# A change to a kernel

A Trainium2 kernel in raw Bass. Each change is traced through the code before it is run; then its result is given, and at the end why.

## The inputs

The reference program's inputs, by name, type and shape:

~~~text
x: float32 [16, 512, 128]
adj: float32 [512, 512]
L0_gnn_node_vec1: float32 [512, 10]
L0_gnn_node_vec2: float32 [10, 512]
L0_gnn_W: float32 [896, 128]
L0_gnn_b: float32 [128]
L1_gnn_W1: float32 [256, 128]
L1_gnn_b1: float32 [256]
L1_gnn_g1: float32 [256]
L1_gnn_be1: float32 [256]
L1_gnn_W2: float32 [128, 256]
L1_gnn_b2: float32 [128]
L1_gnn_g2: float32 [128]
L1_gnn_be2: float32 [128]
L2_gnn_Wg0: float32 [128, 128]
L2_gnn_bg0: float32 [128]
L2_gnn_Wg1: float32 [128, 128]
L2_gnn_bg1: float32 [128]
L2_gnn_Wih: float32 [4, 512, 128]
L2_gnn_Whh: float32 [4, 512, 128]
L2_gnn_bih: float32 [4, 512]
L2_gnn_bhh: float32 [4, 512]
L3_gnn_alpha_train: float32 [512]
L3_gnn_w: float32 [128, 128]
L3_gnn_d: float32 [128]
L3_gnn_fc_in_w: float32 [128, 128]
L3_gnn_fc_in_b: float32 [128]
~~~

## The kernel

This version passes the check below. Parts that the changes do not touch are left out, as marked.

~~~python
from contextlib import ExitStack
from math import comb
import concourse.bass as bass
from concourse import mybir
F32 = mybir.dt.float32
F32R = mybir.dt.float32r
ALU = mybir.AluOpType
ACT = mybir.ActivationFunctionType
AX_X = mybir.AxisListType.X
P = 128
B = 16
N = 512
D = 128
NT = N // P
HID = 256
HT = HID // P
# ... lines 17 to 21 left out
EPS = 1e-5
# ... lines 23 to 26 left out
def need(eng, sem, value):
    if isinstance(value, int) and value <= 0:
        return
    eng.wait_ge(sem, value)
class Chain:
    def __init__(self, eng, sem):
        self.eng, self.sem, self.base, self.n = eng, sem, 0, 0
    def link(self, ins):
        self.n += 1
        ins.then_inc(self.sem, 1)
        self.eng.wait_ge(self.sem, self.base + self.n)
def f32(ap):
    return ap.bitcast(F32)
def program(nc, x_t, adj_n, adj_t, nv1_t, nv2, l0_w, l0_b, w1_t, bn1, w2_t, bn2, wg, bg0, bg1,
# ... lines 41 to 43 left out
    x2_dram = nc.dram_tensor("x2_spill", (B, P, N), F32, kind="Internal").ap()
    with ExitStack() as whole:
        def sem(name):
            return whole.enter_context(nc.semaphore(name))
        def sb(name, shape, dt=F32):
            return whole.enter_context(nc.sbuf_tensor(name, shape, dt))
        exponent = whole.enter_context(nc.sbuf_tensor("exponent", [P, 8], F32))
        psum = whole.enter_context(nc.psum_tensor("psum", [P, 8, 512], F32))
        banks = [psum[:, i, :] for i in range(8)]
        ident = whole.enter_context(nc.sbuf_tensor("ident", [P, P], F32))
        scale2 = whole.enter_context(nc.sbuf_tensor("scale2", [P, 1], F32))
# ... lines 55 to 61 left out
        row_sums = sb("row_sums", [P, NT])
# ... lines 63 to 67 left out
        xt, x1 = sb("xt", [P, 2, N]), sb("x1", [P, 2, NT, D])
# ... lines 69 to 71 left out
        first_half(nc, sem, psum, banks, ident, exponent, scale2, shift2, x_t, adj_n, adj_t, nv1_t, nv2, l0_w, l0_b,
                   w1_t, bn1, w2_t, bn2, eye, wg, wih_t, whh_t, bih, bhh, adj_h, adj_l, wih_h, wih_l, whh_h, whh_l,
                   wg_h, wg_l, gate_bias, row_sums, x1_dram, o2_dram, raw, xt, x1, small, small_in, steps)
        second_half(nc, sem, psum, wg_parts, banks, ident, exponent, scale2, shift2, adj_h, adj_l, wih_h, wih_l, whh_h, whh_l,
                    wg_h, wg_l, gate_bias, row_sums, x1_dram, o2_dram, x2_dram, raw, xt, x1, small, steps, out)
class Roots:
    def __init__(self, asked, rooted, exponent):
        self.asked, self.rooted, self.exponent, self.base, self.n = asked, rooted, exponent, 0, 0
    def ask(self, dve, ins):
        self.n += 1
        ins.then_inc(self.asked, 1)
        dve.wait_ge(self.rooted, self.base + self.n)
    def answer(self, nc, pool, ap):
        self.n += 1
        pool.wait_ge(self.asked, self.base + self.n)
        nc.gpsimd.tensor_tensor(ap, ap, self.exponent[:, 0:ap.shape[-1]], ALU.pow).then_inc(self.rooted, 1)
def moments(nc, chain, stats, mv, tiles):
    even, odd = stats[:, 0:tiles, 0:3], stats[:, 0:tiles, 3:6]
    nc.vector.tensor_tensor(mv[:, 0, :], even[:, :, 1], odd[:, :, 1], ALU.add)
    nc.vector.tensor_tensor(mv[:, 1, :], even[:, :, 1], odd[:, :, 1], ALU.subtract)
    chain.link(nc.vector.tensor_tensor(mv[:, 2, :], even[:, :, 2], odd[:, :, 2], ALU.add))
    nc.vector.tensor_scalar(mv[:, 0, :], mv[:, 0, :], 0.5, None, ALU.mult)
    nc.vector.tensor_scalar(mv[:, 2, :], mv[:, 2, :], 1.0 / D, EPS, ALU.mult, ALU.add)
    chain.link(nc.vector.scalar_tensor_tensor(out=mv[:, 1, :], in0=mv[:, 1, :], scalar=0.25, in1=mv[:, 1, :],
                                              op0=ALU.mult, op1=ALU.mult))
class Norm:
    def __init__(self, sb, name, tiles):
        self.tiles = tiles
        self.stats, self.mv = sb(name + "_stats", [P, tiles, 6]), sb(name + "_mv", [P, 3, tiles])
        self.rstd, self.shift = sb(name + "_rstd", [P, tiles]), sb(name + "_shift", [P, tiles])
PAIRED = B // 2
# ... lines 103 to 107 left out
def first_half(nc, sem, psum, banks, ident, exponent, scale2, shift2, x_t, adj_n, adj_t, nv1_t, nv2, l0_w, l0_b,
               w1_t, bn1, w2_t, bn2, eye, wg, wih_t, whh_t, bih, bhh, adj_h, adj_l, wih_h, wih_l, whh_h, whh_l,
               wg_h, wg_l, gate_bias, row_sums, x1_dram, o2_dram, raw, xt, x1, small, small_in, steps):
    RANK = nv2.shape[0]
    with ExitStack() as ctx:
        def sb(name, shape, dt=F32):
            return ctx.enter_context(nc.sbuf_tensor(name, shape, dt))
        adjn = sb("adjn", [P, NT, N])
# ... lines 116 to 120 left out
        x1h, x1l = (shared[:, 1, 2 * i:2 * i + 2, :].rearrange("p i (t d) -> p i t d", d=D) for i in range(2))
        ahat_h, ahat_l = shared[:, 2, :, :], shared[:, 3, :, :]
        w1h, w1l = sb("w1h", [P, HID], F32R), sb("w1l", [P, HID], F32R)
        w2 = sb("w2", [P, HT, D])
        bias0 = sb("bias0", [1, D])
        bias_rows, wgs = (rows_bc[:, 2 * i * D:2 * (i + 1) * D].rearrange("p (k d) -> p k d", d=D) for i in range(2))
        bihs, bhhs = sb("bihs", [P, SKIPS, 4]), sb("bhhs", [P, SKIPS, 4])
        bn1s, bn2s = sb("bn1s", [P, 3, HT]), sb("bn2s", [P, 3])
        ones = sb("ones", [P, P])
        coef = sb("coef", [P, 4, NT])
        deg = sb("deg", [P, 4, NT])
        dinv = sb("dinv", [P, NT])
        smax = sb("smax", [P, 4, NT])
        mix = sb("mix", [P, 2, 2, NT, D])
        aggh, aggl = sb("aggh", [P, 2, N], F32R), sb("aggl", [P, 2, N], F32R)
        z = sb("z", [P, HT, B, N])
        nv1s, nv2s = z[0:RANK, 0, 0, :], z[0:RANK, 0, 1, :]
        diag, squares = (z[:, 1, i, :].rearrange("p (t d) -> p t d", d=P) for i in range(2))
# ... lines 139 to 145 left out
        zstats = sb("zstats", [P, HT, B, 6])
        stats, mv = sb("stats", [P, 2 * NT, 6]), sb("mv", [P, 3, 2 * NT])
        rstd, shift = sb("rstd", [P, 2 * NT]), sb("shift", [P, 2 * NT])
        zmv, sc1, sh1 = sb("zmv", [P, HT, 2]), sb("sc1", [P, HT]), sb("sh1", [P, HT])
        act1 = adjn[:].rearrange("p (q h) n -> p q h n", q=2)
        o2 = xt
        ostats, omv = sb("ostats", [P, B, 6]), sb("omv", [P, 2])
        spare = mix[:].rearrange("p q i t d -> p (q i t d)")
# ... lines 154 to 157 left out
        asked, rooted = sem("asked"), sem("rooted")
        exponent_ready, ones_ready = sem("exponent_ready"), sem("ones_ready")
        c_adjn, c_adjt, c_w, c_nv, c_rest, c_again = (sem(k) for k in ("c_adjn", "c_adjt", "c_w", "c_nv", "c_rest", "c_again"))
        c_small, c_an = sem("c_small"), sem("c_an")
        dve1, pe_setup = sem("dve1"), sem("pe_setup")
        logits_ready, max_ready, exp_ready = sem("logits_ready"), sem("max_ready"), sem("exp_ready")
        diag_ready, columns_summed = sem("diag_ready"), sem("columns_summed")
        wmix_ready, wmix_hi, dinv_spread, dinv_squared, ahat_scaled, ahat_ready, ahat_hi, ahat_lo = (
            sem(k) for k in ("wmix_ready", "wmix_hi", "dinv_spread", "dinv_squared", "ahat_scaled", "ahat_ready", "ahat_hi", "ahat_lo"))
        w1_hi, w1_lo, kept_hi, kept_lo = sem("w1_hi"), sem("w1_lo"), sem("kept_hi"), sem("kept_lo")
        weights_ready, bias_spread, bias_ready = sem("weights_ready"), sem("bias_spread"), sem("bias_ready")
        xt_loaded, xt_hi, xt_lo = [sem("xt_loaded0"), sem("xt_loaded1")], sem("xt_hi"), sem("xt_lo")
        prod_done, scaled, mixed, biased = sem("prod_done"), sem("scaled"), sem("mixed"), sem("biased")
        shift_ready = sem("shift_ready")
        x1_ready, x1_hi, x1_lo, x1_stored = sem("x1_ready"), sem("x1_hi"), sem("x1_lo"), [sem("x1_stored0"), sem("x1_stored1")]
# ... lines 173 to 179 stand in the diff
        nat_hi, nat_lo, at_hi, sums_spread = sem("nat_hi"), sem("nat_lo"), sem("at_hi"), sem("sums_spread")
        AGG = banks[6:8]
        def z_banks(q, i):
            return banks[6:8] if q < PAIRED - 2 else banks[2 * i:2 * i + 2]
        KEPT = ([(adj_h[:, t, :], adj_l[:, t, :], adjt[:, t, :]) for t in range(NT)]
                + [(wih_h[:, k, :], wih_l[:, k, :], adjn[:, k, :]) for k in range(SKIPS)]
                + [(whh_h[:, k, :], whh_l[:, k, :], logits[:, k, :]) for k in range(SKIPS - 1)]
                + [(wg_h[:], wg_l[:], wgs[:])])
        def kept_in(q):
            return range(2 * (q - 2), 2 * (q - 1)) if 2 <= q < PAIRED else range(0)
# ... lines 190 to 195 left out
        def tile(ap, i):
            return ap[:, i * P:(i + 1) * P]
        def stores_before(b, par):
            return 8 * (b - par)
        def phase_a(slot):
            for q in range(PAIRED + 2):
                slot(q, q < PAIRED, q + 1 < PAIRED, 1 <= q <= PAIRED, q >= 2)
        @block.sync
        def _(sp):
# ... lines 205 to 208 left out
            sp.dma_start(adjn[:], adj_n).then_inc(c_adjn, 16)
            for dst, src in ((w1raw, w1_t), (w2[:], w2_t), (bn1s[:], bn1), (bn2s[:], bn2), (wgs[:], wg), (bihs[:], bih), (bhhs[:], bhh)):
                sp.dma_start(dst, src).then_inc(c_rest, 16)
            def slot(q, now, more, one, two):
# ... lines 213 to 220 left out
                if one and now:
                    for i in range(2):
                        sp.wait_ge(x1_ready, 2 * q - 1 + i)
                        sp.dma_start(x1_dram[2 * q - 2 + i], x1[:, i, :, :].rearrange("p t d -> p (t d)")).then_inc(x1_stored[i], 16)
                if q == 1:
                    sp.wait_ge(columns_summed, 1)
                    for dst, src in ((adjn[:], wih_t), (logits[:, 0:SKIPS - 1, :], whh_t)):
                        sp.dma_start(dst, src).then_inc(c_again, 16)
            phase_a(slot)
            def spill(b, par):
                sp.wait_ge(o2_kept, b + 1)
                sp.dma_start(o2_dram[b], o2[:, par, :]).then_inc(o2_stored[par], 16)
            sp.wait_ge(kept_lo, len(KEPT))
            sp.dma_start(logits, adj_n).then_inc(c_an, 16)
            for b in range(B - 2):
                spill(b, b % 2)
            for par in range(2):
                sp.wait_ge(x1_stored[par], 16 * (B // 2 - 1))
                sp.wait_ge(o2_stored[par], 16 * (B // 2 - 1))
# ... lines 240 to 242 left out
        def _(pool):
            roots = Roots(asked, rooted, exponent)
            nc.gpsimd.memset(exponent[:], -0.5).then_inc(exponent_ready, 1)
            pool.wait_ge(exponent_ready, 1)
            def split_x(q, i):
                pool.wait_ge(xt_hi, 2 * q + i + 1)
                nc.gpsimd.tensor_tensor(xtl[:, i, :], xt[:, i, :], f32(xth[:, i, :]), ALU.subtract).then_inc(xt_lo, 1)
            def add_bias(q, t):
                pool.wait_ge(mixed, NT * q + t + 1)
                m = mix[:, q % 2, :, t, :]
                nc.gpsimd.tensor_tensor(m, m, bias_rows[:], ALU.add).then_inc(biased, 1)
            def split_x1(q, i):
                pool.wait_ge(x1_hi, 2 * q + i + 1)
                nc.gpsimd.tensor_tensor(x1l[:, i, :, :], x1[:, i, :, :], f32(x1h[:, i, :, :]), ALU.subtract).then_inc(x1_lo, 1)
            def square_dinv():
                pool.wait_ge(dinv_spread, 1)
                nc.gpsimd.tensor_tensor(squares, diag, diag, ALU.mult).then_inc(dinv_squared, 1)
            def low_ahat(t):
                pool.wait_ge(ahat_hi, t + 1)
                nc.gpsimd.tensor_tensor(ahat_l[:, t, :], ahat[:, t, :], f32(ahat_h[:, t, :]), ALU.subtract).then_inc(ahat_lo, 1)
            def low_w1():
                pool.wait_ge(w1_hi, 1)
                nc.gpsimd.tensor_tensor(w1l[:], w1raw, f32(w1h[:]), ALU.subtract).then_inc(w1_lo, 1)
            def slot(q, now, more, one, two):
                if q == 1:
                    low_ahat(0)
                    low_ahat(1)
                for t in range(2):
                    if now:
# ... lines 272 to 278 stand in the diff
                if now:
# ... lines 280 to 291 stand in the diff
                    roots.answer(nc, pool, rstd[:])
                if q == PAIRED:
                    nc.gpsimd.tensor_tensor(gate_bias[:], bihs[:], bhhs[:], ALU.add)
            for i in range(2):
                split_x(0, i)
            pool.wait_ge(c_adjt, 16)
            for t in range(NT):
                ins = nc.gpsimd.tensor_tensor(diag[:, t, :], tile(adjt[:, t, :], t), ident[:], ALU.mult)
            ins.then_inc(diag_ready, 1)
            pool.wait_ge(bias_ready, 1)
            phase_a(slot)
            def spread_diagonal(v, column):
                for t in range(NT):
                    ins = nc.gpsimd.tensor_scalar(diags[v][:, t, :], ident[:], column[:, t:t + 1], None, ALU.mult)
                ins.then_inc(cols_ready, 1)
            def less_identity():
                pool.wait_ge(c_an, 16)
                pool.wait_ge(kept_lo, len(KEPT))
                for t in range(NT):
                    nc.gpsimd.tensor_tensor(tile(at[:, t, :], t), tile(at[:, t, :], t), ident[:], ALU.subtract)
                    ins = nc.gpsimd.tensor_tensor(tile(an[:, t, :], t), tile(an[:, t, :], t), ident[:], ALU.subtract)
# ... lines 313 to 317 left out
            def low_t(t):
                pool.wait_ge(at_hi, t + 1)
                nc.gpsimd.tensor_tensor(at_l[:, t, :], at[:, t, :], f32(at_h[:, t, :]), ALU.subtract)
# ... lines 321 to 323 left out
            pool.wait_ge(x1_ready, B)
            spread_diagonal(0, row_sums)
            roots.answer(nc, pool, sc1[:])
# ... lines 327 to 346 left out
            roots.answer(nc, pool, scale2[:])
        @block.scalar
        def _(act):
            act.dma_start(ident[:], eye).then_inc(c_w, 16)
            act.dma_start(wraw[:], l0_w).then_inc(c_w, 16)
            act.dma_start(bias0[:], l0_b).then_inc(c_w, 16)
            act.dma_start(adjt, adj_t).then_inc(c_adjt, 16)
            def split_x(q, i):
                act.wait_ge(xt_loaded[i], 16 * (q + 1))
                need(act, prod_done, NT * q)
                nc.scalar.copy(xth[:, i, :], xt[:, i, :]).then_inc(xt_hi, 1)
            def relu_logits(t):
                act.wait_ge(pe_setup, t + 1)
                nc.scalar.activation(logits[:, t, :], banks[4 + t][:], ACT.Relu).then_inc(logits_ready, 1)
            def exp_logits(t):
                act.wait_ge(max_ready, t + 1)
                nc.scalar.activation(logits[:, t, :], logits[:, t, :], ACT.Exp, bias=smax[:, 1, t:t + 1],
                                     accum_out=smax[:, 2, t:t + 1]).then_inc(exp_ready, 1)
            def sum_columns(tiles):
# ... lines 366 to 368 left out
                for t in tiles:
                    ins = nc.scalar.activation(logits[:, t, :], adjt[:, t, :], ACT.Identity, accum_out=deg[:, 0, t:t + 1])
# ... lines 371 to 374 left out
            nc.scalar.copy(wmix_h[:], wmix).then_inc(wmix_hi, 1)
            for i in range(2):
                split_x(0, i)
            relu_logits(1)
            relu_logits(2)
            exp_logits(0)
# ... lines 381 to 395 stand in the diff
                    need(act, x1_stored[i], 16 * q)
                    need(act, x1_lo, 2 * q - 1 + i)
                for t in tiles:
                    k = NT * i + t
                    ins = nc.scalar.activation(x1[:, i, t, :], mix[:, q % 2, i, t, :], ACT.Identity,
                                               scale=rstd[:, k:k + 1], bias=shift[:, k:k + 1])
# ... lines 402 to 408 stand in the diff
                act.wait_ge(agg_done, 2 * q + i + 1)
                need(act, z_done, HT * (2 * q - 1 + i))
                nc.scalar.copy(aggh[:, i, :], AGG[i][:]).then_inc(agg_hi, 1)
            def keep_z(q, i):
                b = 2 * q + i
                for h in range(HT):
                    act.wait_ge(z_done, HT * b + h + 1)
                    nc.scalar.copy(z[:, h, b, :], z_banks(q, i)[h][:]).then_inc(z_kept, 1)
            def split_ahat():
                act.wait_ge(ahat_ready, 1)
                for t in range(NT):
                    nc.scalar.copy(ahat_h[:, t, :], ahat[:, t, :]).then_inc(ahat_hi, 1)
            def split_kept(n):
                if n == NT:
                    act.wait_ge(c_again, 32)
                high, low, whole = KEPT[n]
                nc.scalar.copy(high, whole).then_inc(kept_hi, 1)
            def slot(q, now, more, one, two):
                if now:
# ... lines 428 to 430 left out
                if one and q > 1:
                    norm(q - 1, 0, range(NT))
                if now:
                    scale_first(q, 1)
                if q == 0:
                    sum_columns((2, 3))
                if q == 1:
                    norm(0, 0, range(NT))
# ... lines 439 to 450 stand in the diff
                    keep_z(q - 2, 1)
                if one and now:
# ... lines 453 to 458 stand in the diff
                if q == 1:
                    act.wait_ge(c_rest, 16 * 7)
                    nc.scalar.copy(w1h[:], w1raw).then_inc(w1_hi, 1)
                for n in kept_in(q):
                    split_kept(n)
                if one:
# ... lines 465 to 471 left out
            def relu(b, par):
                need(act, o2_done, b - 1)
                for h in range(HT):
                    nc.scalar.activation(act1[:, par, h, :], z[:, h, b, :], ACT.Relu,
                                         bias=sh1[:, h:h + 1], scale=sc1[:, h:h + 1]).then_inc(r_ready, 1)
            def keep_spread(v):
                act.wait_ge(k_bc, v + 1)
                if v == 0:
                    nc.scalar.copy(rows_bc[:], banks[2][:]).then_inc(rates_spread, 1)
                else:
                    nc.scalar.copy(rates_bc, banks[3][:]).then_inc(rates_spread, 1)
            def high_n(t):
                act.wait_ge(an_ready, 1)
                act.wait_ge(rates_ready, 1)
                nc.scalar.activation(nat_h[:, t, :], an[:, t, :], ACT.Identity, scale=rates[:, t:t + 1]).then_inc(nat_hi, 1)
            def high_t(t):
                act.wait_ge(at_ready, t + 1)
                nc.scalar.copy(at_h[:, t, :], at[:, t, :]).then_inc(at_hi, 1)
            for b in range(B):
# ... lines 491 to 498 left out
        def _(dve):
            chain = Chain(dve, dve1)
            roots = Roots(asked, rooted, exponent)
            nc.vector.memset(ones[:], 1.0).then_inc(ones_ready, 1)
            dve.wait_ge(c_w, 48)
            nc.vector.tensor_tensor(wmix[:, 0, :], wraw[:, 0, :], ident[:], ALU.add)
            nc.vector.tensor_tensor(wmix[:, 1:3, :], wraw[:, 1:3, :], wraw[:, 3:5, :], ALU.add)
            nc.vector.tensor_copy(wmix[:, 3:5, :], wraw[:, 5:7, :]).then_inc(wmix_ready, 1)
            def logits_max(t):
                dve.wait_ge(logits_ready, t + 1)
                chain.link(nc.vector.reduce_max(smax[:, 0, t:t + 1], logits[:, t, :], AX_X))
                nc.vector.tensor_scalar(smax[:, 1, t:t + 1], smax[:, 0, t:t + 1], -1.0, None, ALU.mult).then_inc(max_ready, 1)
            logits_max(0)
            dve.wait_ge(wmix_hi, 1)
# ... lines 513 to 523 stand in the diff
            chain.link(nc.vector.tensor_tensor(coef[:, 2, :], smax[:, 2, :], smax[:, 3, :], ALU.mult))
            chain.link(nc.vector.tensor_tensor(coef[:, 3, :], coef[:, 2, :], coef[:, 2, :], ALU.mult))
            def ask_dinv():
                dve.wait_ge(diag_ready, 1)
                nc.vector.reduce_sum(deg[:, 1, :], diag, AX_X)
                dve.wait_ge(columns_summed, 1)
# ... lines 530 to 540 stand in the diff
                for t in range(NT):
                    ins = nc.vector.scalar_tensor_tensor(out=ahat[:, t, :], in0=adjt[:, t, :], scalar=dinv[:, t:t + 1],
                                                         in1=banks[7][:], op0=ALU.mult, op1=ALU.mult)
                ins.then_inc(ahat_scaled, 1)
            def ahat_diagonal():
                dve.wait_ge(ahat_scaled, 1)
                dve.wait_ge(dinv_squared, 1)
                nc.vector.tensor_tensor(on_diagonal, on_diagonal, squares, ALU.add).then_inc(ahat_ready, 1)
            def combine(q, t):
                m = mix[:, q % 2, :, t, :]
                dve.wait_ge(scaled, NT * q + t + 1)
                for k in (2, 3, 4):
                    chain.link(nc.vector.scalar_tensor_tensor(out=m, in0=scaled_block(t, k), scalar=coef[:, k - 1, t:t + 1],
                                                              in1=m, op0=ALU.mult, op1=ALU.add))
                nc.vector.tensor_tensor(m, m, scaled_block(t, 0), ALU.add).then_inc(mixed, 1)
# ... lines 556 to 563 stand in the diff
                    dve.wait_ge(biased, NT * q + t + 1)
                    for i in range(2):
                        ins = nc.vector.bn_stats(stats[:, NT * i + t, :], mix[:, q % 2, i, t, :])
                return ins
            def low_agg(q, i):
                dve.wait_ge(agg_hi, 2 * q + i + 1)
                nc.vector.tensor_tensor(aggl[:, i, :], AGG[i][:], f32(aggh[:, i, :]), ALU.subtract).then_inc(agg_lo, 1)
            def shift_of(q):
# ... lines 572 to 577 stand in the diff
                nc.vector.tensor_tensor(low, whole, f32(high), ALU.subtract).then_inc(kept_lo, 1)
            def slot(q, now, more, one, two):
                if now:
                    combine(q, 0)
# ... lines 582 to 593 stand in the diff
                    count_mix(q, (2,))
                if one:
                    low_agg(q - 1, 0)
                if now:
                    need(dve, x1_ready, 2 * q)
                    chain.link(count_mix(q, (NT - 1,)))
                    moments(nc, chain, stats, mv, 2 * NT)
                    nc.vector.tensor_tensor(rstd[:], mv[:, 1, :], mv[:, 2, :], ALU.add).then_inc(asked, 1)
                if q == 0:
                    scale_ahat()
                if two:
# ... lines 605 to 613 stand in the diff
            phase_a(slot)
            roots.base, roots.n = PAIRED + 1, 0
            dve.wait_ge(z_counted, B)
            for h in range(HT):
                ins = nc.vector.bn_aggr(zmv[:, h, :], zstats[:, h, :, :].rearrange("p b s -> p (b s)"))
            chain.link(ins)
            nc.vector.tensor_tensor(sh1[:], zmv[:, :, 0], bn1s[:, 0, :], ALU.add)
            roots.ask(dve, nc.vector.tensor_scalar(sc1[:], zmv[:, :, 1], EPS, None, ALU.add))
            nc.vector.tensor_tensor(sh1[:], bn1s[:, 0, :], sh1[:], ALU.subtract)
            chain.link(nc.vector.tensor_tensor(sc1[:], sc1[:], bn1s[:, 1, :], ALU.mult))
            chain.link(nc.vector.tensor_tensor(sh1[:], sh1[:], sc1[:], ALU.mult))
            nc.vector.tensor_tensor(sh1[:], sh1[:], bn1s[:, 2, :], ALU.add).then_inc(bn1_ready, 1)
# ... lines 626 to 632 stand in the diff
                nc.vector.scalar_tensor_tensor(out=nat_l[:, t, :], in0=an[:, t, :], scalar=rates[:, t:t + 1], in1=f32(nat_h[:, t, :]),
                                               op0=ALU.mult, op1=ALU.subtract).then_inc(nat_lo, 1)
            for b in range(B):
                keep_o2(b, b % 2)
                if 5 <= b < 9:
                    low_n(b - 5)
# ... lines 639 to 645 stand in the diff
            chain.link(nc.vector.tensor_tensor(shift2[:], shift2[:], bn2s[:, 2:3], ALU.add))
        @block.tensor
        def _(pe):
            def keep_busy(times, bank):
                operand = wmix_h[:].rearrange("p k d -> p (k d)")
                for _ in range(times):
                    pe.matmul(banks[bank][:], wmix_h[:, 0, :], operand[:, 0:N], start=True, stop=True)
            pe.wait_ge(ones_ready, 1)
            for _ in range(4):
                pe.matmul(tile(banks[0][:], 0), ones[:], ones[:], start=True, stop=True)
# ... lines 656 to 663 stand in the diff
                    pe.wait_ge(xt_lo, 2 * q + 2)
                need(pe, mixed, NT * q + t - 1)
                first = 3 * (t % 2)
                wh, wl = wmix_h[:].rearrange("p k d -> p (k d)"), wmix_l[:].rearrange("p k d -> p (k d)")
                for i in range(2):
                    x = (tile(xth[:, i, :], t), tile(xtl[:, i, :], t))
# ... lines 670 to 672 left out
            def hidden(q, i):
                if q >= PAIRED - 2:
                    pe.wait_ge(agg_lo, 2 * q + i + 1)
                    pe.wait_ge(mixed, NT * PAIRED)
                    pe.wait_ge(z_kept, HT * (2 * (q - 1) + i + 1))
                elif i == 0:
                    pe.wait_ge(agg_lo, 2 * q + 2)
                else:
                    pe.wait_ge(z_kept, HT * (2 * q + 1))
                for h in range(HT):
                    matmul3(pe, z_banks(q, i)[h][:], (tile(w1h[:], h), tile(w1l[:], h)), (aggh[:, i, :], aggl[:, i, :]),
                            True, True).then_inc(z_done, 1)
            def aggregate(q, i):
                pe.wait_ge(x1_lo, 2 * q + i + 1)
                if q < PAIRED - 1:
                    need(pe, z_kept, HT * 2 * q)
                else:
                    pe.wait_ge(agg_lo, 2 * q - 1 + i)
                for t in range(NT):
                    if q == 0 and i == 0:
                        pe.wait_ge(ahat_lo, t + 1)
                    mm = matmul3(pe, AGG[i][:], (x1h[:, i, t, :], x1l[:, i, t, :]), (ahat_h[:, t, :], ahat_l[:, t, :]),
                                 t == 0, t == NT - 1)
                mm.then_inc(agg_done, 1)
            def slot(q, now, more, one, two):
                if now:
# ... lines 699 to 706 stand in the diff
                    pe.wait_ge(w1_lo, 1)
                if two:
                    hidden(q - 2, 0)
                if now:
                    products(q, 2)
# ... lines 712 to 718 stand in the diff
                    keep_busy(12, 7)
                    pe.wait_ge(dinv_spread, 1)
# ... lines 721 to 727 stand in the diff
                if one:
                    for i in range(2):
                        aggregate(q - 1, i)
            phase_a(slot)
            keep_busy(12, 4)
            def second(b, par):
                need(pe, o2_counted, b - 1)
                for h in range(HT):
                    pe.wait_ge(r_ready, HT * b + h + 1)
                    mm = pe.matmul(banks[par][:], w2[:, h, :], act1[:, par, h, :], start=(h == 0), stop=(h == HT - 1))
                mm.then_inc(o2_done, 1)
            def spread_column(v):
                pe.wait_ge(cols_ready, v + 1)
                for t in range(NT):
# ... lines 742 to 747 stand in the diff
                if b == 1:
                    spread_column(1)
            keep_busy(16, 4)
BABY = 3
POWERS = [1, 2, 3]
KS = STEPS + 1
ROWS = 2 * BABY
def second_half(nc, sem, psum, wg_parts, banks, ident, exponent, scale2, shift2, adj_h, adj_l, wih_h, wih_l, whh_h, whh_l,
                wg_h, wg_l, gate_bias, row_sums, x1_dram, o2_dram, x2_dram, raw, o2_pair, x1_pair, small, steps, out):
    with ExitStack() as ctx:
        def sb(name, shape, dt=F32):
            return ctx.enter_context(nc.sbuf_tensor(name, shape, dt))
# ... lines 760 to 766 left out
        o2 = [o2_pair[:, (B - 1 - j) % 2, :] for j in range(GB)]
        x2 = [x1_pair[:, (B - 1 - j) % 2, :, :] for j in range(GB)]
# ... lines 769 to 780 left out
        with ExitStack() as early:
            def scratch(name, shape, dt=F32):
                return early.enter_context(nc.sbuf_tensor(name, shape, dt))
# ... lines 784 to 814 left out
        def wide_tile(n, t):
            return banks[wide_first(n) + t // 2][:, (t % 2) * 2 * D:(t % 2 + 1) * 2 * D]
# ... lines 817 to 821 left out
        def product_banks(g, j):
            if isinstance(g, int) and g == G - 1:
                return banks[0:2] if j == 1 else banks[2:4]
# ... lines 825 to 839 left out
        lws_ready, bcols_zero, vpad_zero, weff_done, k_chain = (
            sem(k) for k in ("lws_ready", "bcols_zero", "vpad_zero", "weff_done", "k_chain"))
        p_done, p_hi, p_lo = sem("p_done"), sem("p_hi"), sem("p_lo")
        b_done, b_kept, v_kept, f_done, f_kept = (sem(k) for k in ("b_done", "b_kept", "v_kept", "f_done", "f_kept"))
        e_ready, e_hi, bc_done, bc_kept, vt_done, vt_kept, q_done, bias_kept, constants_ready = (
            sem(k) for k in ("e_ready", "e_hi", "bc_done", "bc_kept", "vt_done", "vt_kept", "q_done", "bias_kept", "constants_ready"))
        s = {name: sem(name) for name in (
# ... lines 847 to 852 left out
        front_loaded, x2_stored = ([sem(f"{k}{j}") for j in range(GB)] for k in ("front_loaded", "x2_stored"))
# ... lines 854 to 862 left out
        power_done, power_hi, power_lo = ([sem(f"{k}{j}") for j in range(GB)] for k in ("power_done", "power_hi", "power_lo"))
# ... lines 864 to 866 left out
        out_stored = [sem(f"out_stored{j}") for j in range(GB)]
        GATE_BANK = {0: 0, 2: 1, 1: 2, 3: 3}
        FB = banks[4:6]
        UB = banks[6:8]
        HB = [banks[GATE_BANK[1]], FB[0]]
# ... lines 872 to 874 left out
        def tile(ap, i):
            return ap[:, i * P:(i + 1) * P]
# ... lines 877 to 1031 left out
        def _(sp):
            def backwards(n):
                return n * -1 + (B - 1)
            def prep(g, j):
# ... lines 1036 to 1038 left out
                sp.dma_start(o2[j], o2_dram[b]).then_inc(front_loaded[j], 16)
# ... lines 1040 to 1072 left out
        def _(pool):
            chain = Chain(pool, s["pool_links"])
            def root(norm, asked, shifted, count, tiles=None):
                pool.wait_ge(asked, count)
# ... lines 1077 to 1079 left out
                rstd = norm.rstd[:, tiles]
# ... lines 1081 to 1089 left out
                nc.gpsimd.tensor_tensor(norm.shift[:, tiles], mean, rstd, ALU.mult).then_inc(shifted, 1)
            def power_of(norm, asked, shifted, count, tiles=None):
                pool.wait_ge(asked, count)
                tiles = tiles or slice(0, norm.tiles)
                rstd = norm.rstd[:, tiles]
                chain.link(nc.gpsimd.tensor_tensor(rstd, rstd, exponent[:, 0:rstd.shape[-1]], ALU.pow))
                nc.gpsimd.tensor_tensor(norm.shift[:, tiles], norm.mv[:, 0, tiles], rstd, ALU.mult).then_inc(shifted, 1)
            def turn(g, j):
                (power_of if g == 0 else root)(x2_norm[j], x2_asked, x2_shift, GB * g + j + 1)
            def norm(g, j):
# ... lines 1100 to 1102 left out
                nc.gpsimd.tensor_tensor(low[:], x2[j], f32(high[:]), ALU.subtract).then_inc(x2_lo, 1)
            def x3sum(g, j):
                (power_of if g == G - 1 else root)(x3_norm[j], x3_asked, x3_shift, GB * g + j + 1)
            def x3split(g, j):
# ... lines 1107 to 1109 left out
                nc.gpsimd.tensor_tensor(low[:], x3[:, j, :, :], f32(high[:]), ALU.subtract).then_inc(x3_lo, 1)
# ... lines 1111 to 1125 left out
            def split_e():
                pool.wait_ge(e_hi, 1)
                nc.gpsimd.tensor_tensor(e_l[:], e[:], f32(e_h[:]), ALU.subtract).then_inc(constants_ready, 1)
# ... lines 1129 to 1131 left out
        def _(act):
# ... lines 1133 to 1146 left out
            def evens(g, low):
                act.wait_ge(state_ready, CELLS * g + GB)
                ones, twos = (in1_l, in2_l) if low else (in1_h, in2_h)
# ... lines 1150 to 1155 left out
            def rest(g, low):
                act.wait_ge(state_ready, CELLS * g + GB + 2)
                ones, twos = (in1_l, in2_l) if low else (in1_h, in2_h)
# ... lines 1159 to 1170 left out
            def prep(g, j):
# ... lines 1172 to 1174 left out
                nc.scalar.activation(o2[j], o2[j], ACT.Identity, scale=scale2[:, 0:1], bias=shift2[:, 0:1]).then_inc(normed2, 1)
            def norm(g, j):
# ... lines 1177 to 1182 left out
                nc.scalar.copy(nodes(n)[0][:], x2[j]).then_inc(x2_hi, 1)
            def gather(g, j, conv):
                n = GB * g + j
                act.wait_ge(gathered, conv_of(n, conv))
                nc.scalar.copy(gathers(n)[0], FB[j][:]).then_inc(gat_hi, 1)
# ... lines 1188 to 1193 left out
            def x3split(g, j):
# ... lines 1195 to 1198 left out
                nc.scalar.copy(x3_parts(g, j)[0][:], x3[:, j, :, :]).then_inc(x3_hi, 1)
            def x3t(g, j):
# ... lines 1201 to 1203 left out
                nc.scalar.copy(powers(g, j)[0][0], product_banks(g, j)[j][:]).then_inc(power_hi[j], 1)
            def power(g, j, k):
                act.wait_ge(power_done[j], BABY * g + k + 1)
                nc.scalar.copy(powers(g, j)[0][k], product_banks(g, j)[(j + k) % 2][:]).then_inc(power_hi[j], 1)
            def coefs(g, j, half):
                need(act, inner_done, 2 * g)
                for t in (2 * half, 2 * half + 1):
                    bank = product_banks(g, j)[t % 2]
                    act.wait_ge(coef_done, NT * (GB * g + j) + t + 1)
                    nc.scalar.copy(gh[:, t, j, :], bank[:, 2 * D:3 * D]).then_inc(coef_hi, 1)
            def inner(g, half):
                need(act, giant_done, 2 * g)
                act.wait_ge(inner_summed, 2 * g + half + 1)
                nc.scalar.copy(halves(vh, half), halves(z1, half)).then_inc(inner_hi, 1)
# ... lines 1218 to 1237 left out
            def high(k, t):
                act.wait_ge(p_done, NT * k + t + 1)
                nc.scalar.copy(pow_h[k + 1][:, t, :], product_bank(k, t)[:]).then_inc(p_hi, 1)
            def split_e():
                act.wait_ge(e_ready, 1)
                nc.scalar.copy(e_h[:], e[:]).then_inc(e_hi, 1)
# ... lines 1244 to 1253 left out
        def _(dve):
            chain = Chain(dve, links)
            def cell_step(g, c):
# ... lines 1257 to 1270 left out
                if t < p - 1:
                    nc.vector.tensor_tensor(st_h[:, 0:n], o[:, 0:n], tc[:, 0:n], ALU.mult).then_inc(state_hi, 1)
                    chain.link(nc.vector.tensor_tensor(whole_h[:, 0:n], o[:, 0:n], tc[:, 0:n], ALU.mult))
                    nc.vector.tensor_tensor(st_l[:, 0:n], whole_h[:, 0:n], f32(st_h[:, 0:n]), ALU.subtract).then_inc(state_ready, 1)
# ... lines 1275 to 1277 left out
                for (a, _), (b, dst_h) in zip(outputs(c, o, in1_h, in2_h), outputs(c, tc, in1_h, in2_h)):
                    ins = nc.vector.tensor_tensor(dst_h, a, b, ALU.mult)
                ins.then_inc(state_hi, 1)
                chain.link(nc.vector.tensor_tensor(whole_h[:, 0:n], o[:, 0:n], tc[:, 0:n], ALU.mult))
                for (a, dst_l), (_, dst_h) in zip(outputs(c, whole_h, in1_l, in2_l), outputs(c, whole_h, in1_h, in2_h)):
                    ins = nc.vector.tensor_tensor(dst_l, a, f32(dst_h), ALU.subtract)
                ins.then_inc(state_ready, 1)
            def stats_of(norm, tiles, asked, first=0):
                for i, ap in enumerate(tiles, first):
                    ins = nc.vector.bn_stats(norm.stats[:, i, :], ap)
                ins.then_inc(asked, 1)
            def spread_of(norm, tiles, asked, first=0):
# ... lines 1290 to 1301 left out
                nc.vector.tensor_tensor(norm.rstd[:, columns], gap, var, ALU.add).then_inc(asked, 1)
# ... lines 1303 to 1309 left out
            def gather(g, j, conv):
# ... lines 1311 to 1313 left out
                nc.vector.tensor_tensor(low, FB[j][:], f32(high), ALU.subtract).then_inc(gat_lo, 1)
            def weight0(g, j):
# ... lines 1316 to 1323 left out
                nc.vector.scalar_tensor_tensor(out=flat(low[:]), in0=pre[:, j, :], scalar=0.0, in1=f32(flat(high[:])),
                                               op0=ALU.max, op1=ALU.subtract).then_inc(h1_lo, 1)
# ... lines 1326 to 1335 left out
            def x3t(g, j):
                dve.wait_ge(power_hi[j], BABY * g + 1)
                high, low = powers(g, j)
                nc.vector.tensor_tensor(low[0], product_banks(g, j)[j][:], f32(high[0]), ALU.subtract).then_inc(power_lo[j], 1)
            def power(g, j, k):
                dve.wait_ge(power_hi[j], BABY * g + k + 1)
                high, low = powers(g, j)
                nc.vector.tensor_tensor(low[k], product_banks(g, j)[(j + k) % 2][:], f32(high[k]), ALU.subtract).then_inc(power_lo[j], 1)
            def coefs(g, j, half):
# ... lines 1345 to 1348 left out
                for t in (2 * half, 2 * half + 1):
# ... lines 1350 to 1353 left out
                    nc.vector.tensor_tensor(gl[:, t, j, :], bank[:, 2 * D:3 * D], f32(gh[:, t, j, :]),
                                            ALU.subtract).then_inc(coef_lo, 1)
# ... lines 1356 to 1359 left out
            def inner_low(g, half):
                dve.wait_ge(inner_hi, 2 * g + half + 1)
                nc.vector.tensor_tensor(halves(vl, half), halves(z1, half), f32(halves(vh, half)),
                                        ALU.subtract).then_inc(inner_lo, 1)
# ... lines 1364 to 1366 left out
            def x3low(g, j):
# ... lines 1368 to 1370 left out
                nc.vector.tensor_tensor(low[:], x3[:, j, :, :], f32(high[:]), ALU.subtract).then_inc(x3_lo, 1)
# ... lines 1372 to 1383 left out
            def layer_input(g, j):
                dve.wait_ge(h_hi, GB * g + j + 1)
                nc.vector.scalar_tensor_tensor(out=whole_rows(in1_l)[:, j, :], in0=pre[:, j, :], scalar=0.0, in1=f32(whole_rows(in1_h)[:, j, :]),
                                               op0=ALU.max, op1=ALU.subtract).then_inc(h_ready, 1)
# ... lines 1388 to 1397 left out
            def low(k, t):
                dve.wait_ge(p_hi, NT * k + t + 1)
                nc.vector.tensor_tensor(pow_l[k + 1][:, t, :], product_bank(k, t)[:], f32(pow_h[k + 1][:, t, :]),
                                        ALU.subtract).then_inc(p_lo, 1)
# ... lines 1402 to 1409 left out
            def row_sum():
# ... lines 1411 to 1419 left out
                nc.vector.tensor_tensor(vpad_l[:], vpad[:], f32(vpad_h[:]), ALU.subtract).then_inc(v_kept, 1)
# ... lines 1421 to 1444 left out
            def mix(j):
# ... lines 1446 to 1448 left out
                for k in range(STEPS - j):
                    ek = e[:, k % BABY, k // BABY, :]
                    factor = DT * comb(j + k, k) + (1.0 if j == 0 and k == 0 else 0.0)
                    ins = nc.vector.scalar_tensor_tensor(out=ek, in0=bp[:, j, :], scalar=factor, in1=ek,
# ... lines 1453 to 1476 left out
        def _(pe):
# ... lines 1478 to 1629 left out
            def weff():
                pe.wait_ge(lws_ready, 1)
                pe.matmul(tile(banks[0][:], 0), lws[:], lw[:], start=True, stop=True).then_inc(weff_done, 1)
# ... lines 1633 to 1740 left out
~~~

## The check

Each version is built for the chip and then run in the instruction-level simulator with its race detector on. The run must end, and the outputs must be finite and agree with the reference within bounds. A version can fail by a data race, a semaphore race, a deadlock, NaN or inf, wrong values, a read of memory that it has not written, or a refusal by the build. The simulator fills memory that was never written with NaN and refuses most reads of bytes that still belong to an earlier tile.

## Change 1, to the kernel above

~~~diff
--- before.py
+++ after.py
@@ -173,7 +173,7 @@
         agg_done, agg_hi, agg_lo = sem("agg_done"), sem("agg_hi"), sem("agg_lo")
         z_done, z_kept, z_counted = sem("z_done"), sem("z_kept"), sem("z_counted")
         bn1_ready = sem("bn1_ready")
-        r_ready = sem("r_ready")
+        r_ready, row_summed = sem("r_ready"), sem("row_summed")
         o2_done, o2_kept, o2_counted, o2_stored = sem("o2_done"), sem("o2_kept"), sem("o2_counted"), [sem("o2_stored0"), sem("o2_stored1")]
         k_alpha, rates_ready, cols_ready, k_bc, rates_spread, an_ready, at_ready = (
             sem(k) for k in ("k_alpha", "rates_ready", "cols_ready", "k_bc", "rates_spread", "an_ready", "at_ready"))
@@ -272,7 +272,7 @@
                         add_bias(q, t)
                     if q == 1:
                         low_ahat(2 + t)
-                    if one:
+                    if one and q < PAIRED:
                         split_x1(q - 1, t)
                 if q == 0:
                     roots.answer(nc, pool, dinv[:])
@@ -280,12 +280,12 @@
                     add_bias(q, 2)
                 if more:
                     split_x(q + 1, 0)
-                if q == 0:
-                    square_dinv()
                 if now:
                     add_bias(q, 3)
                 if more:
                     split_x(q + 1, 1)
+                if q == 0:
+                    square_dinv()
                 if q == 1:
                     low_w1()
                 if now:
@@ -381,15 +381,24 @@
             exp_logits(1)
             relu_logits(3)
             exp_logits(2)
+            act.wait_ge(c_adjn, 16)
+            nc.scalar.activation(adjn[:, NT - 1, :], adjn[:, NT - 1, :], ACT.Identity, accum_out=coef[:, 0, NT - 1:NT]).then_inc(row_summed, 1)
             exp_logits(3)
             act.wait_ge(bias_spread, 1)
             for i in range(2):
-                ins = nc.scalar.copy(bias_rows[:, i, :], tile(banks[6][:], 0))
+                ins = nc.scalar.copy(bias_rows[:, i, :], tile(banks[3][:], 0))
             ins.then_inc(bias_ready, 1)
             def scale_first(q, t):
                 act.wait_ge(prod_done, NT * q + t + 1)
+                if q == 0 and t == 0:
+                    act.wait_ge(row_summed, 2)
                 nc.scalar.activation(mix[:, q % 2, :, t, :], scaled_block(t, 1), ACT.Identity,
                                      scale=coef[:, 0, t:t + 1]).then_inc(scaled, 1)
+            def spread_dinv():
+                act.wait_ge(rooted, 1)
+                for t in range(NT):
+                    ins = nc.scalar.activation(diag[:, t, :], ident[:], ACT.Identity, scale=dinv[:, t:t + 1])
+                ins.then_inc(dinv_spread, 1)
             def norm(q, i, tiles):
                 if 0 in tiles:
                     act.wait_ge(shift_ready, q + 1)
@@ -402,7 +411,7 @@
                 if NT - 1 in tiles:
                     ins.then_inc(x1_ready, 1)
             def split_x1(q, i):
-                act.wait_ge(x1_ready, 2 * q + i + 1)
+                act.wait_ge(x1_ready, B if q == PAIRED - 1 else 2 * q + i + 1)
                 need(act, agg_done, 2 * q - 1 + i)
                 nc.scalar.copy(x1h[:, i, :, :], x1[:, i, :, :]).then_inc(x1_hi, 1)
             def split_agg(q, i):
@@ -439,12 +448,12 @@
                     split_ahat()
                 if one:
                     split_x1(q - 1, 0)
+                if q == PAIRED:
+                    split_x1(q - 1, 1)
                 if two:
                     keep_z(q - 2, 0)
-                if one:
+                if one and now:
                     norm(q - 1, 1, range(NT))
-                if q == PAIRED:
-                    split_x1(q - 1, 1)
                 if now:
                     scale_first(q, 2)
                 if two:
@@ -453,6 +462,8 @@
                     split_x1(q - 1, 1)
                 if now:
                     scale_first(q, 3)
+                if q == 0:
+                    spread_dinv()
                 if more:
                     for i in range(2):
                         split_x(q + 1, i)
@@ -513,11 +524,11 @@
             nc.vector.tensor_tensor(wmix_l[:], wmix, f32(wmix_h[:]), ALU.subtract).then_inc(weights_ready, 1)
             logits_max(1)
             logits_max(2)
+            logits_max(3)
             dve.wait_ge(c_adjn, 16)
-            nc.vector.reduce_sum(coef[:, 0, 0:2], adjn[:, 0:2, :], AX_X)
-            logits_max(3)
-            chain.link(nc.vector.reduce_sum(coef[:, 0, 2:4], adjn[:, 2:4, :], AX_X))
-            nc.vector.tensor_copy(row_sums[:], coef[:, 0, :])
+            chain.link(nc.vector.reduce_sum(coef[:, 0, 0:NT - 1], adjn[:, 0:NT - 1, :], AX_X))
+            dve.wait_ge(row_summed, 1)
+            nc.vector.tensor_copy(row_sums[:], coef[:, 0, :]).then_inc(row_summed, 1)
             nc.vector.tensor_tensor(coef[:, 1, :], coef[:, 0, :], coef[:, 0, :], ALU.mult)
             dve.wait_ge(exp_ready, NT)
             chain.link(nc.vector.reciprocal(smax[:, 3, :], smax[:, 2, :]))
@@ -530,11 +541,6 @@
                 chain.link(nc.vector.tensor_tensor(deg[:, 2, :], coef[:, 0, :], deg[:, 0, :], ALU.add))
                 chain.link(nc.vector.tensor_tensor(deg[:, 3, :], deg[:, 2, :], deg[:, 1, :], ALU.subtract))
                 nc.vector.tensor_scalar(dinv[:], deg[:, 3, :], 1.0, None, ALU.add).then_inc(asked, 1)
-            def spread_dinv():
-                dve.wait_ge(rooted, 1)
-                for t in range(NT):
-                    ins = nc.vector.tensor_scalar(diag[:, t, :], ident[:], dinv[:, t:t + 1], None, ALU.mult)
-                ins.then_inc(dinv_spread, 1)
             def scale_ahat():
                 dve.wait_ge(dinv_spread, 1)
                 dve.wait_ge(pe_setup, NT + 1)
@@ -556,8 +562,12 @@
             def count_z(q, i):
                 b = 2 * q + i
                 for h in range(HT):
-                    dve.wait_ge(z_kept, HT * b + h + 1)
-                    ins = nc.vector.bn_stats(zstats[:, h, b, :], z[:, h, b, :])
+                    if q == PAIRED - 1:
+                        dve.wait_ge(z_done, HT * b + h + 1)
+                        ins = nc.vector.bn_stats(zstats[:, h, b, :], z_banks(q, i)[h][:])
+                    else:
+                        dve.wait_ge(z_kept, HT * b + h + 1)
+                        ins = nc.vector.bn_stats(zstats[:, h, b, :], z[:, h, b, :])
                 ins.then_inc(z_counted, 1)
             def count_mix(q, tiles):
                 for t in tiles:
@@ -572,6 +582,19 @@
                 dve.wait_ge(rooted, q + 2)
                 nc.vector.scalar_tensor_tensor(out=shift[:], in0=mv[:, 0, :], scalar=-1.0, in1=rstd[:],
                                                op0=ALU.mult, op1=ALU.mult).then_inc(shift_ready, 1)
+            def norm_last():
+                q, i = PAIRED - 1, 1
+                dve.wait_ge(shift_ready, q + 1)
+                dve.wait_ge(x1_stored[i], 16 * q)
+                dve.wait_ge(x1_lo, 2 * q)
+                for t in range(NT):
+                    k = NT * i + t
+                    ins = nc.vector.tensor_scalar(x1[:, i, t, :], mix[:, q % 2, i, t, :], rstd[:, k:k + 1], shift[:, k:k + 1],
+                                                  ALU.mult, ALU.add)
+                ins.then_inc(x1_ready, 1)
+            def low_last(i):
+                dve.wait_ge(x1_hi, B - 1 + i)
+                nc.vector.tensor_tensor(x1l[:, i, :, :], x1[:, i, :, :], f32(x1h[:, i, :, :]), ALU.subtract).then_inc(x1_lo, 1)
             def low_kept(n):
                 high, low, whole = KEPT[n]
                 dve.wait_ge(kept_hi, n + 1)
@@ -582,12 +605,14 @@
                     combine(q, 1)
                 if q == 0:
                     ask_dinv()
+                if q == PAIRED:
+                    norm_last()
+                    for i in range(2):
+                        low_last(i)
                 if two:
                     count_z(q - 2, 0)
                 if now:
                     combine(q, 2)
-                if q == 0:
-                    spread_dinv()
                 if now:
                     count_mix(q, (0, 1))
                     combine(q, 3)
@@ -605,9 +630,11 @@
                     count_z(q - 2, 1)
                 if one:
                     low_agg(q - 1, 1)
+                if q == PAIRED - 1:
+                    shift_of(q)
                 for n in kept_in(q):
                     low_kept(n)
-                if now:
+                if now and q < PAIRED - 1:
                     shift_of(q)
                 if q == 0:
                     ahat_diagonal()
@@ -626,7 +653,8 @@
             def keep_o2(b, par):
                 dve.wait_ge(o2_done, b + 1)
                 need(dve, o2_stored[par], stores_before(b, par))
-                nc.vector.tensor_copy(o2[:, par, :], banks[par][:]).then_inc(o2_kept, 1)
+                if b < B - 1:
+                    nc.vector.tensor_copy(o2[:, par, :], banks[par][:]).then_inc(o2_kept, 1)
                 nc.vector.bn_stats(ostats[:, b, :], banks[par][:]).then_inc(o2_counted, 1)
             def low_n(t):
                 dve.wait_ge(nat_hi, t + 1)
@@ -639,7 +667,9 @@
             dve.wait_ge(o2_counted, B)
             chain.link(nc.vector.bn_aggr(omv[:], ostats[:].rearrange("p b s -> p (b s)")))
             nc.vector.tensor_tensor(shift2[:], omv[:, 0:1], bn2s[:, 0:1], ALU.add)
-            roots.ask(dve, nc.vector.tensor_scalar(scale2[:], omv[:, 1:2], EPS, None, ALU.add))
+            nc.vector.tensor_scalar(scale2[:], omv[:, 1:2], EPS, None, ALU.add).then_inc(asked, 1)
+            nc.vector.tensor_copy(o2[:, (B - 1) % 2, :], banks[(B - 1) % 2][:]).then_inc(o2_kept, 1)
+            dve.wait_ge(rooted, PAIRED + 3)
             nc.vector.tensor_tensor(shift2[:], bn2s[:, 0:1], shift2[:], ALU.subtract)
             chain.link(nc.vector.tensor_tensor(scale2[:], scale2[:], bn2s[:, 1:2], ALU.mult))
             chain.link(nc.vector.tensor_tensor(shift2[:], shift2[:], scale2[:], ALU.mult))
@@ -656,8 +686,9 @@
             pe.wait_ge(c_nv, 32)
             for t in range(NT):
                 pe.matmul(banks[4 + t][:], tile(nv1s, t), nv2s, start=True, stop=True).then_inc(pe_setup, 1)
+            pe.wait_ge(c_w, 48)
+            pe.matmul(tile(banks[3][:], 0), ones[0:1, :], bias0[:], start=True, stop=True).then_inc(bias_spread, 1)
             pe.wait_ge(weights_ready, 1)
-            keep_busy(4, 0)
             def products(q, t):
                 if t == 0:
                     pe.wait_ge(xt_hi, 2 * q + 2)
@@ -699,8 +730,7 @@
                     products(q, 0)
                 if q == 0:
                     pe.wait_ge(logits_ready, NT)
-                    pe.wait_ge(ones_ready, 1)
-                    pe.matmul(tile(banks[6][:], 0), ones[0:1, :], bias0[:], start=True, stop=True).then_inc(bias_spread, 1)
+                    pe.wait_ge(bias_ready, 1)
                 if now:
                     products(q, 1)
                 if q == 2:
@@ -712,7 +742,7 @@
                 if two:
                     hidden(q - 2, 1)
                 if q == PAIRED:
-                    keep_busy(9, 4)
+                    keep_busy(4, 4)
                 if now:
                     products(q, 3)
                 if q == 0:
@@ -721,7 +751,6 @@
                     for t in range(NT):
                         mm = pe.matmul(tile(banks[7][:], t), ones[:], diag[:, t, :], start=True, stop=True)
                     mm.then_inc(pe_setup, 1)
-                    pe.wait_ge(bias_ready, 1)
                     keep_busy(8, 6)
                 if q == 1:
                     keep_busy(12, 6)
@@ -742,6 +771,7 @@
                     mm = pe.matmul(tile(banks[2 + v][:], t), ones[:], diags[v][:, t, :], start=True, stop=True)
                 mm.then_inc(k_bc, 1)
             pe.wait_ge(z_kept, HT * B)
+            pe.wait_ge(z_counted, B)
             spread_column(0)
             for b in range(B):
                 second(b, b % 2)
~~~

### Trace

1. Hunks in order.
 - New semaphore `row_summed`.
 - Pool: `split_x1` only for q<8; `square_dinv` moved after `split_x(1,1)`.
 - ACT setup: sums `adjn[:,3,:]` in place into `coef[:,0,3]`; bias copied from bank 3, not 6; `scale_first(0,0)` waits `row_summed` 2; `spread_dinv` comes from DVE.
 - ACT `split_x1` waits `x1_ready` 16 for q=7; in slot 8 `norm(7,1)` goes and `split_x1(7,1)` moves up.
 - DVE setup: sums tiles 0:3 and copies `row_sums` with an increment. `spread_dinv` leaves.
 - DVE: `count_z(7,i)` reads PSUM; `norm_last`, `low_last` new; `shift_of(7)` before `low_kept`; the last `o2` copy delayed.
 - PE: bias matmul into bank 3 during setup; keep_busy counts changed; a wait on `z_counted` 16 before `spread_column(0)`.

2. Row sums. ACT waits `c_adjn` 16 and writes `coef[:,0,3]`, increment 1. DVE sums 0:3 under a chain link, waits `row_summed` 1, copies `coef[:,0,:]` to `row_sums`, increment 2. Could DVE's wait for 1 be met by its own increment? That increment is behind the wait, so only ACT's can meet it. ACT reads `coef[:,0,t]` after 2, which follows the linked reduction. The in-place write touches `adjn[:,3,:]`, DVE reads tiles 0 to 2, so they are disjoint, and Identity keeps the value. The reload of `adjn` at q=1 waits `columns_summed`, later in the setup flow than the wait for 2.

3. Startup cycle? ACT's sum follows `exp_logits(2)`, needing `max_ready` 3, from `logits_max(2)`, issued before DVE's wait. `logits_max(3)` needs `relu_logits(3)`, issued before ACT's sum. No cycle there.

4. Bias in bank 3. PE waits `c_w` 48 (`bias0` is its third load), `ones` was waited for earlier. The logits use banks 4 to 7 and `products(0,0)` banks 0 to 2. `products(0,1)` starts at bank 3 and is preceded by `pe.wait_ge(bias_ready, 1)`. ACT reaches the bias copies after `exp_logits(3)`, which needs nothing of `products`. The wait removed before `keep_busy(8, 6)` guarded bank 6, now free of bias; its logits were read by `logits_ready` 4.

5. `spread_dinv` on ACT. It waits `rooted` 1, from the pool's answer for `dinv`. Is `diag` still being read? DVE's `reduce_sum(deg[:,1,:], diag)` precedes the chain and `asked`, hence `rooted`. `ident` arrived under `c_w`, reaching ACT at the latest through `row_summed`, since DVE had waited 48. DVE's `scale_ahat` reads `dinv` behind `dinv_spread`, transitively behind `rooted`. The PE and the pool also wait `dinv_spread`.

6. Slot 0 cycle? Pool: add_bias 0, 1, answer, add_bias 2, `split_x(1,0)` needing `xt_hi` 3, add_bias 3, `split_x(1,1)` needing 4, then `square_dinv`. ACT: scale_first 2, 3, `spread_dinv`, split_x of q=1 needing `prod_done` 4. PE issues `products(0,3)` before its wait on `dinv_spread`. DVE's `scale_ahat` comes after the rstd request and needs ACT and PE only; `ahat_diagonal` then needs `dinv_squared`, and `shift_of(0)` the pool's second answer. All are reachable.

7. `x1_ready` has two producers in slot 8. Before it the value is 14. ACT's `norm(7,0)` and DVE's `norm_last` add one each in either order. Who waits for 15? `split_x1(7,0)` now waits 16, `split_x1(7,1)` 16, the pool 16; SP waits up to 2·7-1+1=14, DVE `need` up to 14. Can DVE's increment disturb the wait for 14? `norm_last` first waits `x1_stored[1]` 112, the seventh store there, itself behind 14. No printed wait is ambiguous.

8. `norm_last` operands: `rstd` came behind `rooted` 9, `shift` behind `shift_ready` 8, and `mix[:,1,1]` was read after `biased`. Overwriting `x1[:,1]`: the store is done, and the pool's last read is `split_x1(6,1)`, closed by `x1_lo` 14. ACT's copy of it precedes that through `x1_hi` 14.

9. `low_last(0)` waits `x1_hi` 15, `low_last(1)` 16. ACT's copies need `agg_done` 13 and 14, so PE has finished reading both old `x1l` halves. Pool contributes 14 to `x1_lo`, then DVE 15 and 16, ordered by its wait for 14. PE's `aggregate(7,i)` waits 15 and 16. Does ACT in slot 8 wait for DVE while DVE waits for ACT? ACT issues norm(7,0), then waits 16; DVE issues `norm_last`, needing only slot 7 work, then waits `x1_hi`. The loop is open. PE `hidden(6,1)` needs `z_kept` 24, given in slot 7, so the later `keep_z` gets its data.

10. `count_z(7,i)` from PSUM. For b=14, h=0 both DVE and ACT wait `z_done` 29, then both read bank 0; b=15 uses banks 2 and 3. The data is complete. Later writers: `second` writes banks 0, 1, `spread_column` banks 2, 3; both sit behind `z_kept` 32 and `z_counted` 16. `keep_busy(12, 4)` is in bank 4. What of the two reads in one bank? The Trainium skill's PSUM page says that ScalarE and VectorE reads of one bank and quadrant at the same time collide on the chip. Nothing in the code orders them. The check runs in a simulator, and a memory race needs at least one write; whether its conflict rule includes reads against reads is not shown. This stays a real exposure, not a certain failure.

11. Tail. `asked` totals 1+8+1+1=11; `rooted` PAIRED+3=11 equals the old base 9 plus 2. The delayed copy reads bank 1; the PE then only keeps bank 4 busy. Its destination `o2[:,1,:]` had its stores waited to 8·14=112 in `keep_o2(15,1)`. SP's spills wait `o2_kept` up to 14 only. `o2_counted` still comes from the bn_stats after each copy.

12. Pool after the phase now has only `x1_ready` 16 before `spread_diagonal(0, row_sums)`, no longer `x1_hi` 16. If `diags` lies in `spare` (mix), both readers of mix are covered by 16. The lines placing `diags` are left out, so no fault can be taken from them.

13. Weighing: semaphore counts, cycles and buffer reuse close on the printed lines. The riskiest new access is `bn_stats` on `z_banks(7,i)[h]`: against writers it is closed by `pe.wait_ge(z_counted, B)`, against ACT's simultaneous read nothing closes it. A pass is the likelier forecast, with a bank conflict as the main alternative.

Verdict before the run: it passes the check (chance of passing: 66 in 100).

### Result

The version failed with a data race.

~~~text
PsumBankConflict: PSUM bank conflict (core 0): DVE READ(psum) and the earlier Activation READ(psum) both use PSUM bank 0, partitions 0-31, and nothing orders them: the earlier instruction is Activation instruction #210 and engine DVE is only synchronized with Activation instructions through #209.
Prior Instruction I-822 : ACT TensorCopy wait:S[z_done]>=29 out=[dt.float32@z_set+7168:[[16384, 128], [1, 512]]] in=[dt.float32@psum_set:[[4096, 128], [1, 512]]]  update:S[z_kept]++1
Current Instruction I-1537 : DVE BNStats wait:S[z_done]>=29 out=[dt.float32@zstats_set+84:[[192, 128], [1, 6]]] in=[dt.float32@psum_set:[[4096, 128], [1, 512]]] 
~~~

## Trying a fix

Step 10 found this fault: nothing orders the two bank 0 reads. For b=14, h=0, Activation #210 (`keep_z`) and DVE's BNStats (`count_z`) both wait only `z_done` 29. A repair can order them; delaying the copy until `z_counted` keeps the early statistics.

~~~diff
--- before.py
+++ after.py
@@ -421,4 +421,6 @@
             def keep_z(q, i):
                 b = 2 * q + i
+                if q == PAIRED - 1:
+                    act.wait_ge(z_counted, b + 1)
                 for h in range(HT):
                     act.wait_ge(z_done, HT * b + h + 1)
~~~

ACT now copies b=14 after `z_counted` 15 and b=15 after 16, so both statistics reads of each pair precede its copies. The new risk is a cycle: DVE's counts need `z_done` 29 to 32, and PE's `hidden(7,i)` needs `z_kept` only to 26 and 28, from `keep_z(6,i)`. That stays open. A second fault hidden behind this stop, likely in left-out lines, is the remaining risk. Chance of passing: 86 in 100.

The patched version passed the check.

The pass confirms the cure: `z_counted` 15 and 16 put both copies of each batch behind both counts; the version was not run on a chip. The change's early PSUM statistics stay. Given up is the overlap of ACT's copies with DVE's counts of the same batch; the copies of b=14 may still overlap the counts of b=15, which read other banks. The order is slightly coarser than needed: the h=0 copy also waits for the h=1 count. `pe.wait_ge(z_counted, B)` is now implied by `z_kept` 32; removing it was not tried.

## Why change 1 failed

The deciding rule is that two engines may not access one PSUM bank and quadrant without order, reads included. The Trainium skill's PSUM page states it, and the check applies it. Before the change, `count_z` waited `z_kept` and read `z` in SBUF, so the count followed ACT's copy and never touched the bank. On a chip, overlapping reads raise `PSUM_COLLISION`, and the colliding readers mostly get wrong data.

The trace in hindsight. Step 10 found the exact pair and wrote "Nothing in the code orders them", then set it aside with "a memory race needs at least one write". That was assumed: the PSUM page cited in the same step includes reads against reads, and the check's list does not exempt them. A missing order, already established, was enough to forecast a failure. Step 13 repeated the error by ranking it below a pass.

Step 11 also slipped: "`o2_counted` still comes from the bn_stats after each copy" fails for b=15, where the copy now follows both the count and the `asked` increment. That copy is still on DVE with no other printed user of bank 1 then, so it adds no fault. The counts in steps 7 to 9 recount correctly.

To carry over. When a read is moved from an SBUF copy to a PSUM bank that another engine also accesses, look for waits that order the two engines' accesses, directly or through other engines; a shared wait on the producing matmul does not order them, and two unordered reads of one bank and quadrant by different engines already conflict.
